# Chunked recurrent attention block followed by a top-two routed expert layer

A Trainium2 kernel in raw Bass, and a series of changes to it. Each change is traced through the code, then its result is given.

The kernel walks eight sequences in four 128-token chunks each, with the sync, Pool, scalar, tensor and vector engines running separate instruction streams that meet only through named semaphores. For each sequence DVE normalises rows into `rowA`, picks two experts per token and writes row positions into `slot`, and Pool scatters the rows into the DRAM tensor `routed` by indirect DMA, counted on `s_scat[c]`. `rowA` holds two sequences by parity, and `slot` is rewritten for every sequence. After the last sequence Pool fills the padding rows from `zrow` under `s_pads`. SP then loads 40 tiles of 256 rows, the engines apply one expert to each, and Pool adds the results into `out` by accumulating DMAs counted on `s_acc`.

## The inputs

The reference program's inputs, by name, type and shape:

~~~text
L0_attn_x: float32 [8, 512, 256]
L0_attn_Wq: float32 [256, 512]
L0_attn_Wk: float32 [256, 512]
L0_attn_Wv: float32 [256, 256]
L0_attn_Wb: float32 [256, 4]
L0_attn_Wg: float32 [256, 256]
L0_attn_Wo: float32 [256, 256]
L0_attn_norm_w: float32 [64]
L0_ffn_router_w: float32 [8, 256]
L0_ffn_w1: float32 [8, 1024, 256]
L0_ffn_w2: float32 [8, 256, 1024]
~~~

## The kernel

This version passes the check below. Parts that the changes do not touch are left out, as marked.

~~~python
import concourse.bass as bass
from concourse import mybir
from contextlib import ExitStack
P = 128
B, N, D = 8, 512, 256
H, DK, DV = 4, 128, 64
E, HID = 8, 1024
T = B * N // P
C = N // P
KC = D // P
KH = HID // P
EPS = 1e-5
PE_TOK = 2 * P
REGION = B * N + PE_TOK
SPARE = E * REGION
ROWS = SPARE + PE_TOK
RW = D + 4
MAXT = 2 * B * N // PE_TOK + E
PADS = 2 * E + 1
LEVELS = 7
W_SCALE = 256.0
H_SCALE = 64.0
PIECE = 2 * E * HID // T
def build(nc, x, wq, wk, wvg, wb, wo, norm_w, router, w1, w2, fconst, iconst, out):
    fp32, fp16, i32 = mybir.dt.float32, mybir.dt.float16, mybir.dt.int32
    ALU, ACT, AX = mybir.AluOpType, mybir.ActivationFunctionType, mybir.AxisListType
    ctx = ExitStack()
    with ctx:
        def sb(name, shape, dt=fp32):
            return ctx.enter_context(nc.sbuf_tensor(name, shape, dt))
        def sem(name):
            return ctx.enter_context(nc.semaphore(name))
        routed = nc.dram_tensor("routed_rows", [ROWS, RW], fp32, kind="Internal").ap()
        table_dram = nc.dram_tensor("tile_table_dram", [P, 2], i32, kind="Internal").ap()
        table_f_dram = nc.dram_tensor("tile_experts_dram", [P, 1], fp32, kind="Internal").ap()
# ... lines 36 to 52 left out
        region = fc[:, 520:528]
        lane = fc[:, 528:529]
        token_id = fc[:, 529:529 + T]
        half_neg = fc[:, 561:577]
# ... lines 57 to 60 left out
        KQ = sb("KQ", [P, 2, H, 2, P])
# ... lines 62 to 66 left out
        AT = KpAT[:, 1, :, :, :]
        Lh = sb("Lh", [P, 2, H, P], fp16)
        Ll = sb("Ll", [P, H, P], fp16)
        X = sb("X", [P, 2, H, P], fp16)
        XT = sb("XT", [P, 2, H, P], fp16)
        Y = sb("Y", [P, H, P], fp16)
        ER = sb("ER", [P, H, P], fp16)
        Z = sb("Z", [P, H, P])
        negI = sb("negI", [P, P], fp16)
        S = sb("S", [P, H, DV])
        R = sb("R", [P, H, DV])
        W = sb("W", [P, H, DV])
# ... lines 79 to 82 left out
        oT = sb("oT", [P, KC, P])
        rowA = sb("rowA", [P, 2 * C, RW])
        xn2T = sb("xn2T", [P, KC, P])
        wst = sb("wst", [P, 2, PIECE])
# ... lines 87 to 108 left out
        slot = sb("slot", [P, 2, C], i32)
        zrow = Z[:, :, :].rearrange("p h n -> p (h n)")[:, 0:RW]
        t8 = [sb(f"t8_{i}", [P, E]) for i in range(8)]
        t8i = sb("t8i", [P, E], i32)
# ... lines 113 to 117 left out
        experts_b = R[:, :, :].rearrange("p h n -> p (h n)")
        xg = rowA[:, :, :].rearrange("p (q a) n -> p q a n", a=2)
        x_f = x_s[:, :, :].rearrange("p c n -> p (c n)").bitcast(fp16).rearrange("p (s k n) -> p s k n", s=4, k=KC)
        xTh, xTl = x_f[:, 0:2, :, :], x_f[:, 2:4, :, :]
# ... lines 122 to 128 left out
        PS = [ctx.enter_context(nc.psum_tensor(f"ps{i}", [P, 512], fp32)) for i in range(8)]
        def heads(ap, n):
            return ap.rearrange("p (h n) -> p h n", h=n)
# ... lines 132 to 207 left out
        s_mv = sem("ln1_variance")
        s_rstd = sem("ln1_rstd")
        s_mv2 = sem("ln2_variance")
        s_rstd2 = sem("ln2_rstd")
        s_xn2 = sem("xn2_ready")
        s_xn2Tp = sem("xn2T_in_psum")
        s_xn2Ts = sem("xn2T_in_sbuf")
        s_lgps = sem("logits_in_psum")
        s_lg = sem("logits_ready")
        s_rd = sem("logit_differences")
        s_rexp = sem("logit_exponentials")
        s_both = sem("expert_masks_ready")
        s_rank = sem("ranks_in_psum")
        s_pos = sem("positions_ready")
        s_slot = sem("slots_ready")
        s_spare = sem("spare_rows_ready")
        s_scat = [sem(f"rows_scattered{c}") for c in range(C)]
        s_tail = sem("tail_tables_ready")
        s_pads = sem("pads_written")
        s_tabd = sem("table_in_dram")
        s_tab = sem("table_loaded")
        s_dve = sem("dve_step")
        s_xg = [sem(f"xg_loaded{q}") for q in range(4)]
        s_gTp = sem("xgT_in_psum")
        s_gTh = sem("xgT_hi_ready")
        s_gTl = sem("xgT_lo_ready")
        s_hps = sem("hidden_in_psum")
        s_gelu = sem("gelu_ready")
        s_hhi = sem("hidden_hi_ready")
        s_hlo = sem("hidden_lo_ready")
        s_yops = sem("expert_out_in_psum")
        s_yrow = sem("expert_rows_ready")
        s_acc = sem("rows_accumulated")
        block = ctx.enter_context(nc.Block())
        def up_to(eng, s, per, t, k):
            b, c = t
            value = b * (per * C) + (per * c + k)
            if not (isinstance(value, int) and value <= 0):
                eng.wait_ge(s, value)
        def hold(eng):
            eng.sem_inc(s_held[eng is pool_engine])
        def before_(t, n):
            return (t[0], t[1] - n)
        def after_(t, n=1):
            return (t[0], t[1] + n)
# ... lines 253 to 258 left out
        def even(ap, lev):
            s = 1 << lev
            return ap.rearrange("p h (n two s) -> p h n two s", two=2, s=s)[:, :, :, 0, :]
        def odd(ap, lev):
            s = 1 << lev
            return ap.rearrange("p h (n two s) -> p h n two s", two=2, s=s)[:, :, :, 1, :]
        def packed(ap, lev):
            return ap.rearrange("p h (n s) -> p h n s", s=1 << lev)
# ... lines 267 to 269 left out
        def col(ap, n):
            return ap.unsqueeze(2).broadcast_to([P, ap.shape[1], n])
        @block.sync
        def _(sp):
            loads = [(fc[:, 0:FCONST], fconst), (mask_in, iconst.rearrange("p a b -> p (a b)")),
# ... lines 275 to 280 left out
                     (normw_s[:, :], norm_w.partition_broadcast(P))]
            sp.dma_start(x_s[:, 0, :], x[0, :, :]).then_inc(s_x[0], 16)
            for dst, src in loads:
                sp.dma_start(dst, src).then_inc(s_const, 16)
            assert len(loads) == CONST_LOADS
            for c in range(1, 3):
                sp.dma_start(x_s[:, c, :], x[c, :, :]).then_inc(s_x[c], 16)
            def store(b, c):
                up_to(sp, s_res, 1, (b, c), 1)
                sp.dma_start(out[bass.ds((b * C + c) * P, P), :], x_s[:, c % C, :]).then_inc(s_x1out[c % C], 16)
            def body(b, par, first, last):
                for c in range(C):
                    up_to(sp, s_wlo, 2, (b, c), 0)
                    for q, src in enumerate((w1, w2)):
                        sp.dma_start(wst[:, q, :], src[bass.ds(b * C + c, 1), :, :].rearrange("a p n -> p (a n)")).then_inc(s_w[q], 16)
                    if not (first and c == 0):
                        store(b, c - 1)
                    if not (last and c >= 1):
                        if not (first and c == 0):
                            sp.wait_ge(s_x1out[(c - 1) % C], b * 16 + (16 if c else 0))
                            up_to(sp, s_xn2, 1, (b, c - 1), 1)
                        d = (c + 3) % C
                        sp.dma_start(x_s[:, d, :], x[bass.ds(b * C + (c + 3), 1), :, :].rearrange("a p n -> p (a n)")).then_inc(s_x[d], 16)
            sequences(sp, body)
            store(B - 1, C - 1)
            sp.wait_ge(s_tail, 1)
            sp.dma_start(table_dram, tab_i[:, :]).then_inc(s_tabd, 16)
            sp.dma_start(table_f_dram, tab_f[:, 0:1]).then_inc(s_tabd, 16)
            sp.wait_ge(s_tabd, 32)
            up_to(sp, s_ops, 1, (B - 1, C - 1), 1)
            sp.dma_start(tab[0:1, :], table_dram.rearrange("p n -> (p n)").unsqueeze(0)).then_inc(s_tab, 16)
            sp.dma_start(experts_b[:, 0:P], table_f_dram.rearrange("p n -> (p n)").partition_broadcast(P)).then_inc(s_tab, 16)
            sp.wait_ge(s_tab, 32)
            sp.wait_ge(s_pads, 16 * PADS)
            for c in range(C):
                sp.wait_ge(s_scat[c], 32 * B + 16)
            def load_rows(i, q):
                row = sp.value_load(tab[0:1, bass.ds(i * 8 + (2 * q + 1), 1)], min_val=0, max_val=SPARE)
                sp.dma_start(xg[:, q % 4, :, :], routed[bass.ds(row, PE_TOK), :].rearrange("(a p) n -> p a n", p=P))\
                    .then_inc(s_xg[q % 4], 16)
            for q in range(3):
                load_rows(0, q)
            def expert_body(i, last):
                for q in range(4):
                    if last and q >= 1:
                        continue
                    value = i * 4 + q
                    if not (isinstance(value, int) and value <= 0):
                        sp.wait_ge(s_yrow, value)
                    load_rows(i, q + 3)
            expert_body(0, False)
            with sp.Fori(1, MAXT // 4 - 1) as i:
                expert_body(i, False)
            expert_body(MAXT // 4 - 1, True)
        @block.gpsimd
        def _(pool):
# ... lines 337 to 339 left out
            def rsqrt(dst, src, n):
                return pool.tensor_tensor(dst, src, half_neg[:, 0:n], ALU.pow)
# ... lines 342 to 344 left out
            def kscale_(t):
                up_to(pool, s_karg, 1, t, 1)
                rsqrt(kscale[:, :], karg[:, :], 2 * H).then_inc(s_kscale, 1)
            def init_inverse(t):
                par = t[1] % 2
                ident_h = ident.unsqueeze(1).broadcast_to([P, H, P])
                up_to(pool, s_z, 1, before_(t, 2), 1)
                hold(pool)
                pool.tensor_copy(X[:, par, :, :], ident_h).then_inc(s_Xi, 1)
                pool.tensor_copy(XT[:, par, :, :], ident_h).then_inc(s_Xi, 1)
            def l_low(t):
                up_to(pool, s_rps, 1, before_(t, 1), 1)
                up_to(pool, s_Lh, 1, t, 1)
                pool.tensor_tensor(Ll[:, :, :], nL, Lh[:, t[1] % 2, :, :], ALU.subtract).then_inc(s_Ll, 1)
# ... lines 359 to 361 left out
            def epilogue2(t):
                up_to(pool, s_mv2, 1, t, 1)
                rsqrt(rstd2[:, :], mv2[:, 1:2], 1).then_inc(s_rstd2, 1)
            def scatter(b, par):
                pool.wait_ge(s_slot, b + 1)
                hold(pool)
                for c in range(C):
                    for k in range(2):
                        pool.indirect_dma_start(
                            out=routed, out_offset=bass.IndirectOffsetOnAxis(ap=slot[:, k, c:c + 1], axis=0),
                            in_=rowA[:, par * C + c, :], in_offset=None).then_inc(s_scat[c], 16)
            ln1((0, 0))
            init_inverse((0, 0))
            kscale_((0, 0))
            l_low((0, 0))
            pool.memset(rowA[:, C:2 * C, :], 0.0).then_inc(s_spare, 1)
            pool.wait_ge(s_spare, 1)
            pool.tensor_scalar(rowA[:, C:2 * C, D + 3], rowA[:, C:2 * C, D + 3], lane, float(B * N), ALU.add, ALU.add).then_inc(s_spare, 1)
            pool.wait_ge(s_spare, 2)
            for c in range(C):
                part = c % 2 * 64
                pool.dma_start(routed[SPARE + 64 * c:SPARE + 64 * (c + 1), :], rowA[part:part + 64, C + c, :]).then_inc(s_scat[c], 16)
            def body(b, par, first, last):
                for c in range(C):
                    t = (b, c)
                    front, epi = not (last and c == C - 1), not (first and c == 0)
                    if epi:
                        epilogue(before_(t, 1))
                    if front:
                        ln1(after_(t))
                        kscale_(after_(t))
                    if epi:
                        epilogue2(before_(t, 1))
                    if front:
                        init_inverse(after_(t))
                    if c == 2 and not first:
                        scatter(b - 1, 1 - par)
                    if front:
                        l_low(after_(t))
            sequences(pool, body)
            epilogue((B - 1, C - 1))
            epilogue2((B - 1, C - 1))
            scatter(B - 1, 1)
            pool.wait_ge(s_tail, 1)
            for e in range(E):
                for a in range(2):
                    pool.indirect_dma_start(
                        out=routed, out_offset=bass.IndirectOffsetOnAxis(ap=pad_idx[:, a, e:e + 1], axis=0),
                        in_=zrow[:, :], in_offset=None).then_inc(s_pads, 16)
            pool.dma_start(out[B * N:B * N + P, :], zrow[:, 0:D]).then_inc(s_pads, 16)
            pool.wait_ge(s_pads, 16 * PADS)
            for c in range(C):
                pool.wait_ge(s_x1out[c], 16 * B)
            def accumulate(i, q):
                pool.wait_ge(s_yrow, i * 4 + (q + 1))
                for a in range(2):
                    value = i * 128 + (32 * q + 16 * a)
                    if not (isinstance(value, int) and value <= 0):
                        pool.wait_ge(s_acc, value)
                    hold(pool)
                    pool.indirect_dma_start(
                        out=out, out_offset=bass.IndirectOffsetOnAxis(ap=yidx[:, q, a:a + 1], axis=0),
                        in_=yrow[:, q % 2, a, :], in_offset=None, compute_op=ALU.add).then_inc(s_acc, 16)
            for q in range(4):
                accumulate(0, q)
            with pool.Fori(1, MAXT // 4) as i:
                for q in range(4):
                    accumulate(i, q)
            pool.wait_ge(s_acc, 32 * MAXT)
        @block.scalar
        def _(act):
            def evac(dst, src, scale=1.0):
                return act.activation(dst, src, ACT.Copy, scale=scale)
            def xnT_evac(t):
                up_to(act, s_qps, 1, before_(t, 1), 1)
# ... lines 437 to 445 left out
            def q_evac(t):
                up_to(act, s_ops, 1, before_(t, 2), 1)
                up_to(act, s_qps, 1, t, 1)
                act.activation(KQ[:, t[1] % 2, :, 1, :], p_q, ACT.Copy,
                               scale=float(DK) ** -0.5).then_inc(s_qs, 1)
            def kT_evac(t):
                up_to(act, s_kTp, 1, t, 1)
                evac(KQ[:, t[1] % 2, :, 0, :], p_kT).then_inc(s_kTs, 1)
# ... lines 454 to 485 left out
            def split_hi(b, c):
                for q in range(2):
                    act.wait_ge(s_w[q], b * (16 * C) + 16 * (c + 1))
                    if q == 0:
                        dst, src = w1_hi[:, bass.ds(b * (C * PIECE) + c * PIECE, PIECE)], wst[:, q, :]
                    else:
                        n = PIECE // D
                        dst = w2_s[:, bass.ds(b * (C * n) + c * n, n), 0, :]
# ... lines 494 to 506 left out
            def body(b, par, first, last):
                for c in range(C):
                    t = (b, c)
                    front, epi = not (last and c == C - 1), not (first and c == 0)
                    nxt, prv = after_(t), before_(t, 1)
                    if front:
                        xnT_evac(nxt)
                    y_evac(t, 1)
                    y_evac(t, 2)
                    if front:
                        k_square(nxt)
                    if epi:
                        oT_evac(prv)
                    y_evac(t, 3)
                    if c == 1 and not first:
                        route_exp(b - 1)
                    if front:
                        q_evac(nxt)
                    y_evac(t, 4)
                    if front:
                        kT_evac(nxt)
                    y_evac(t, 5)
                    if front:
                        tanh_g(nxt)
                    y_evac(t, 6)
                    if epi:
                        xn2T_evac(prv)
                    r_evac(t)
                    if front:
                        l_high(nxt)
                    split_hi(b, c)
                    w_evac(t)
                    o_square(t)
            sequences(act, body)
            last_tile = (B - 1, C - 1)
            oT_evac(last_tile)
            xn2T_evac(last_tile)
            route_exp(B - 1)
            def xT_hi(i, q):
                act.wait_ge(s_gTp, i * 4 + (q + 1))
                if not (isinstance(i, int) and i * 4 + q < 2):
                    act.wait_ge(s_hps, i * 16 + 4 * (q - 1))
                evac(xTh[:, q % 2, :, :], p_gT).then_inc(s_gTh, 1)
            def hidden(i, q):
                for m in range(4):
                    act.wait_ge(s_hps, i * 16 + (4 * q + m + 1))
                    if not (isinstance(i, int) and i * 4 + q < 1):
                        act.wait_ge(s_hlo, i * 16 + (4 * (q - 1) + m + 1))
                    if m == 0 and not (isinstance(i, int) and i * 4 + q < 2):
                        act.wait_ge(s_yops, i * 4 + (q - 1))
                    act.activation(hf[:, m, :], p_h[m][:, :], ACT.Gelu, scale=1.0 / W_SCALE).then_inc(s_gelu, 1)
# ... lines 558 to 563 left out
            def expert_body(i, last):
                for q in range(4):
                    if not (last and q >= 2):
                        xT_hi(i, q + 2)
                    if not (last and q == 3):
                        hidden(i, q + 1)
            expert_body(0, False)
            with act.Fori(1, MAXT // 4 - 1) as i:
                expert_body(i, False)
            expert_body(MAXT // 4 - 1, True)
        @block.tensor
        def _(pe):
            def mm(dst, lhsT, rhs, start=True, stop=True, **kw):
                return pe.matmul(dst, lhsT, rhs, start=start, stop=stop, **kw)
# ... lines 578 to 609 left out
            def vg_proj(t, k):
                up_to(pe, s_kp, 1, t, 1)
                last = mm(p_kv, xnT[:, k, :], wvg_s[:, k, :], k == 0, k == KC - 1)
                if k == KC - 1:
                    last.then_inc(s_vgps, 1)
            def gram(t, a, ranked=None):
                up_to(pe, s_kTs, 1, t, 1)
                up_to(pe, s_qs, 1, t, 1)
# ... lines 618 to 726 left out
            def body(b, par, first, last):
                for c in range(C):
                    t = (b, c)
                    front, epi = not (last and c == C - 1), not (first and c == 0)
                    nxt, prv = after_(t), before_(t, 1)
                    y_make(t, 0)
                    if front:
                        xnT_make(nxt)
                    p_make(t)
                    y_make(t, 1)
                    if front:
                        beta_proj(nxt)
                        k_proj(nxt, 0)
                    x_make(t, 1)
                    if front:
                        k_proj(nxt, 1)
                    y_make(t, 2)
                    if epi:
                        oT_make(prv, nxt if front else t)
                    if front:
                        q_proj(nxt, 0)
                    x_make(t, 2)
                    if front:
                        q_proj(nxt, 1)
                    y_make(t, 3)
                    if epi:
                        wo_make(prv)
                    x_make(t, 3)
                    if c == 2 and not first:
                        up_to(pe, s_xnTs, 1, nxt, 1)
                        rank(b - 1)
                    if front:
                        k_transposes(nxt)
                    y_make(t, 4)
                    if front:
                        vg_proj(nxt, 0)
                    x_make(t, 4)
                    if front:
                        vg_proj(nxt, 1)
                    y_make(t, 5)
                    if epi:
                        xn2T_make(prv, (par * C + c - 1) % (2 * C))
                    out_state(t, not front)
                    x_make(t, 5)
                    if front:
                        gram(nxt, 0)
                    y_make(t, 6)
                    if epi:
                        logits_make(prv)
                    x_make(t, 6)
                    if front:
                        gram(nxt, 1, b if c == 2 and not first else None)
                    residual_make(t)
                    correction_make(t)
                    w_make(t)
                    state_make(t)
                    out_chunk(t)
# ... lines 784 to 802 left out
            def expert_of(i, q):
                return pe.value_load(tab[0:1, bass.ds(i * 8 + 2 * q, 1)], min_val=0, max_val=E - 1)
# ... lines 805 to 838 left out
            def expert_body(i, last):
                for q in range(4):
                    if not (last and q >= 2):
                        xT_make(i, q + 2)
                    if not (last and q == 3):
                        up(i, q + 1)
                    down(i, q)
# ... lines 846 to 850 left out
        def _(dve):
            class Own:
                base, n = 0, 0
            def step(ins):
                Own.n += 1
                ins.then_inc(s_dve, 1)
            def settled():
                dve.wait_ge(s_dve, Own.base + Own.n)
            def link(ins):
                step(ins)
                settled()
            def ln1_stats(t):
# ... lines 863 to 866 left out
                link(dve.bn_aggr(mv[:, :], st6[:, :]))
                dve.tensor_scalar(mv[:, 1:2], mv[:, 1:2], EPS, None, ALU.add).then_inc(s_mv, 1)
            def ln1(t):
                up_to(dve, s_rstd, 1, t, 1)
# ... lines 871 to 873 left out
            def k_norm(t):
# ... lines 875 to 877 left out
                step(dve.tensor_scalar(karg[:, H:2 * H], eb[:, :], 1.0, None, ALU.add))
                link(dve.tensor_scalar(ks[:, H:2 * H], ks[:, 0:H], 1e-12, None, ALU.add))
                dve.tensor_tensor(karg[:, 0:H], ks[:, H:2 * H], karg[:, H:2 * H], ALU.mult).then_inc(s_karg, 1)
            def k_prime(t):
                up_to(dve, s_ops, 1, before_(t, 2), 1)
                up_to(dve, s_kscale, 1, t, 1)
                dve.tensor_tensor(Kp[:, t[1] % 2, :, :], p_kv.rearrange("p (h n) -> p h n", h=H),
                                  col(kscale[:, 0:H], DK), ALU.mult).then_inc(s_kp, 1)
# ... lines 886 to 904 left out
            def level_zero_t(t):
                up_to(dve, s_Xi, 2, t, 2)
                up_to(dve, s_Lh, 1, t, 1)
                hold(dve)
                par = t[1] % 2
                dve.copy_predicated(odd(XT[:, par, :, :], 0), level_mask(0, 1, H), odd(Lh[:, par, :, :], 0))
            def level_zero(t):
                up_to(dve, s_yps, 7, t, 1)
                hold(dve)
                dve.copy_predicated(even(X[:, t[1] % 2, :, :], 0), level_mask(0, 0, H), packed(p_y, 0)).then_inc(s_xup, 1)
            def level_update(t, lev):
                up_to(dve, s_xps, 6, t, lev)
                hold(dve)
                par = t[1] % 2
                dve.copy_predicated(even(X[:, par, :, :], lev), level_mask(lev, 0, H), packed(p_x, lev))
                dve.copy_predicated(odd(XT[:, par, :, :], lev), level_mask(lev, 1, H), packed(p_xt, lev)).then_inc(s_xup, 1)
# ... lines 921 to 928 left out
            def state(t):
                up_to(dve, s_ops, 1, t, 1)
                if t[1] < C - 1:
                    dve.wait_ge(s_ups, t[0] * (C - 1) + (t[1] + 1))
                    dve.tensor_tensor(S[:, :, :], S[:, :, :], p_u, ALU.add).then_inc(s_s, 1)
                else:
                    dve.memset(S[:, :, :], 0.0).then_inc(s_s, 1)
            def o_scale(t):
                up_to(dve, s_osq, 1, t, 1)
                link(dve.tensor_reduce(osum[:, :], osq[:, :, :], AX.X, ALU.add))
                dve.tensor_scalar(oarg[:, :], osum[:, :], 1.0 / DV, EPS, ALU.mult, ALU.add).then_inc(s_oarg, 1)
            def o_norm(t):
                up_to(dve, s_ors, 1, t, 1)
                up_to(dve, s_oTp, 1, before_(t, 1), 1)
                link(dve.tensor_tensor(osq[:, :, :], p_o, col(ors[:, :], DV), ALU.mult))
                dve.tensor_tensor(oo[:, :, :], osq[:, :, :], gs[:, t[1] % 2, :, :], ALU.mult).then_inc(s_on, 1)
            def residual(t):
                up_to(dve, s_wops, 1, t, 1)
                s_ = t[1] % C
                dve.tensor_tensor(x_s[:, s_, :], x_s[:, s_, :], p_wo, ALU.add).then_inc(s_res, 1)
                up_to(dve, s_res, 1, t, 1)
                link(dve.bn_stats(st6b[:, :], x_s[:, s_, :]))
                hold(dve)
                link(dve.bn_aggr(mv2[:, :], st6b[:, :]))
                dve.tensor_scalar(mv2[:, 1:2], mv2[:, 1:2], EPS, None, ALU.add).then_inc(s_mv2, 1)
            def ln2(t, row, scattered):
                if scattered is not None:
                    dve.wait_ge(s_scat[t[1] % C], scattered)
                up_to(dve, s_rstd2, 1, t, 1)
                dve.tensor_scalar(rowA[:, row, 0:D], x_s[:, t[1] % C, :], mv2[:, 0:1], rstd2[:, 0:1],
                                  ALU.subtract, ALU.mult).then_inc(s_xn2, 1)
            def logits_copy(t):
                up_to(dve, s_lgps, 1, t, 1)
                dve.tensor_copy(logits[:, t[1] % C, :], p_lg).then_inc(s_lg, 1)
            def split_lo(b, c):
                for q in range(2):
                    dve.wait_ge(s_whi, b * (2 * C) + (2 * c + q + 1))
                    if q == 0:
                        at = bass.ds(b * (C * PIECE) + c * PIECE, PIECE)
                        lo, hi, src = w1_lo[:, at], w1_hi[:, at], wst[:, q, :]
                    else:
                        n = PIECE // D
                        at = bass.ds(b * (C * n) + c * n, n)
                        lo, hi, src = w2_s[:, at, 1, :], w2_s[:, at, 0, :], wst[:, q, :].rearrange("p (m n) -> p m n", n=D)
                    dve.scalar_tensor_tensor(lo, src, W_SCALE, hi, ALU.mult, ALU.subtract).then_inc(s_wlo, 1)
            def route_masks(b, par):
                diff, ex, a0, a1, a2, a3 = r8[0:6]
                m1, tm, m2, ssum, g1, g2, g2s, tm2, gd = r1
                rows = rowA[:, par * C:(par + 1) * C, :]
                pref_c = pref.unsqueeze(1).broadcast_to([P, C, E])
                dve.wait_ge(s_lg, b * C + C)
                step(dve.tensor_reduce(m1[:, :], logits[:, :, :], AX.X, ALU.max))
                yield
                dve.tensor_tensor(diff[:, :, :], logits[:, :, :], col(m1[:, :], E), ALU.subtract).then_inc(s_rd, 1)
                yield
                dve.wait_ge(s_rd, b + 1)
                step(dve.scalar_tensor_tensor(a0[:, :, :], diff[:, :, :], 0.0, pref_c, ALU.is_equal, ALU.mult))
                yield
                step(dve.tensor_reduce(tm[:, :], a0[:, :, :], AX.X, ALU.max))
                yield
                step(dve.tensor_tensor(first[:, :, :], a0[:, :, :], col(tm[:, :], E), ALU.is_equal))
                step(dve.tensor_scalar(rows[:, :, D + 2], tm[:, :], -1.0, float(E), ALU.mult, ALU.add))
                yield
                step(dve.scalar_tensor_tensor(a1[:, :, :], first[:, :, :], -1e30, diff[:, :, :], ALU.mult, ALU.add))
                yield
                step(dve.tensor_reduce(m2[:, :], a1[:, :, :], AX.X, ALU.max))
                yield
                step(dve.tensor_tensor(a2[:, :, :], a1[:, :, :], col(m2[:, :], E), ALU.is_equal))
                yield
                step(dve.tensor_tensor(a3[:, :, :], a2[:, :, :], pref_c, ALU.mult))
                yield
                step(dve.tensor_reduce(tm2[:, :], a3[:, :, :], AX.X, ALU.max))
                yield
                step(dve.tensor_tensor(second[:, :, :], a3[:, :, :], col(tm2[:, :], E), ALU.is_equal))
                yield
                dve.tensor_tensor(both[:, :, :], first[:, :, :], second[:, :, :], ALU.add).then_inc(s_both, 1)
                dve.wait_ge(s_rexp, b + 1)
                step(dve.tensor_reduce(ssum[:, :], ex[:, :, :], AX.X, ALU.add))
                step(dve.tensor_tensor(a0[:, :, :], ex[:, :, :], second[:, :, :], ALU.mult))
                yield
                step(dve.tensor_reduce(g2[:, :], a0[:, :, :], AX.X, ALU.add))
                step(dve.reciprocal(g1[:, :], ssum[:, :]))
                yield
                step(dve.tensor_tensor(g2s[:, :], g2[:, :], g1[:, :], ALU.mult))
                yield
                step(dve.tensor_tensor(rows[:, :, D + 1], g1[:, :], g2s[:, :], ALU.subtract))
                step(dve.tensor_copy(rows[:, :, D], g2s[:, :]))
                step(dve.tensor_copy(rows[:, :, D + 3], fc[:, bass.ds(b * C + 529, C)]))
                yield
            def route_slots(b, scattered):
                dve.wait_ge(s_rank, b + 1)
                step(dve.tensor_copy(rbase[:, 0, :], run[:, :]))
                for c in range(C):
                    yield
                    dst = rbase[:, c + 1, :] if c < C - 1 else run[:, :]
                    step(dve.tensor_tensor(dst, rbase[:, c, :], p_tot[:, c * E:(c + 1) * E], ALU.add))
                yield
                dve.tensor_tensor(pos[:, :, :], rbase[:, :, :], p_rank.rearrange("p (c e) -> p c e", c=C), ALU.add).then_inc(s_pos, 1)
                yield
                dve.wait_ge(s_pos, b + 1)
                for k, m in enumerate((first, second)):
                    step(dve.tensor_tensor(r8[6 + k][:, :, :], pos[:, :, :], m[:, :, :], ALU.mult))
                yield
                for k in range(2):
                    step(dve.tensor_reduce(r1[k][:, :], r8[6 + k][:, :, :], AX.X, ALU.add))
                yield
                for c in range(C):
                    dve.wait_ge(s_scat[c], scattered)
                step(dve.tensor_copy(slot[:, 0, :], r1[0][:, :]))
                dve.tensor_copy(slot[:, 1, :], r1[1][:, :]).then_inc(s_slot, 1)
                yield
            def on(gen):
                if gen is not None:
                    settled()
                    next(gen, None)
            def all_of(gen):
                for _ in gen:
                    settled()
            dve.wait_ge(s_const, 16 * CONST_LOADS)
            dve.wait_ge(s_init, 2)
            step(dve.tensor_scalar(negI[:, :], ident, -1.0, None, ALU.mult))
            step(dve.tensor_scalar(before_neg, before, -1.0, None, ALU.mult))
            step(dve.tensor_scalar(normw_s[:, :], normw_s[:, :], 0.5, None, ALU.mult))
            step(dve.tensor_copy(mask_s[:, :, :].rearrange("p a b -> p (a b)"), mask_in))
            link(dve.tensor_copy(run[:, :], region))
# ... lines 1054 to 1061 left out
            def body(b, par, first_, last_):
                gen = None
                for c in range(C):
                    t = (b, c)
                    front, epi = not (last_ and c == C - 1), not (first_ and c == 0)
                    nxt, prv = after_(t), before_(t, 1)
                    if c == 1 and not first_:
                        gen = route_masks(b - 1, 1 - par)
                    if front:
                        ln1_stats(nxt)
                    level_zero_t(t)
                    level_zero(t)
                    on(gen)
                    if epi:
                        o_scale(prv)
                    if front:
                        ln1(nxt)
                    on(gen)
                    r_make(t)
                    on(gen)
                    level_update(t, 1)
                    on(gen)
                    if epi:
                        o_norm(prv)
                    on(gen)
                    level_update(t, 2)
                    if front:
                        k_norm(nxt)
                    on(gen)
                    level_update(t, 3)
                    if front:
                        k_prime(nxt)
                    if c == 2 and not first_:
                        gen = route_slots(b - 1, (b - 1) * 32 + 16)
                    on(gen)
                    if epi:
                        residual(prv)
                    on(gen)
                    level_update(t, 4)
                    on(gen)
                    if epi:
                        if c == 0:
                            ln2(prv, (par * C + c - 1) % (2 * C), None)
                        else:
                            ln2(prv, par * C + c - 1, None if first_ else (b - 1) * 32 + 16)
                    on(gen)
                    level_update(t, 5)
                    on(gen)
                    if front:
                        v_gate(nxt)
                    on(gen)
                    level_update(t, 6)
                    on(gen)
                    if front:
                        masked_gram(nxt, 0)
                        on(gen)
                        masked_gram(nxt, 1)
                    on(gen)
                    correct(t)
                    if epi:
                        logits_copy(prv)
                    on(gen)
                    split_lo(b, c)
                    on(gen)
                    state(t)
                    if gen is not None:
                        all_of(gen)
                        gen = None
            start = Own.n
            body(0, 0, True, False)
            per_seq = OWN_PER_SEQ
            first_n = Own.n
            with dve.Fori(0, (B - 2) // 2) as pair:
                for n, par in enumerate((1, 0)):
                    Own.base, Own.n = pair * (2 * per_seq) + (first_n + n * per_seq), 0
                    body(pair * 2 + (1 + n), par, False, False)
                    assert Own.n == per_seq, Own.n
            Own.base, Own.n = first_n + (B - 2) * per_seq, 0
            body(B - 1, 1, False, True)
            last_tile = (B - 1, C - 1)
            o_scale(last_tile)
            o_norm(last_tile)
            residual(last_tile)
            ln2(last_tile, 2 * C - 1, None)
            logits_copy(last_tile)
            all_of(route_masks(B - 1, 1))
            all_of(route_slots(B - 1, 32 * (B - 1) + 16))
            cnt, ntf, cum, prev, ge, oneh, rw, tmp = t8
            settled()
            step(dve.memset(zrow[:, 0:D + 3], 0.0))
            step(dve.tensor_scalar(zrow[:, D + 3:D + 4], lane, float(B * N), None, ALU.add))
            link(dve.tensor_tensor(cnt[:, :], run[:, :], region, ALU.subtract))
            for a in range(2):
                step(dve.tensor_scalar(pad_idx[:, a, :], run[:, :], lane, float(a * P), ALU.add, ALU.add))
            link(dve.tensor_scalar(t8i[:, :], cnt[:, :], float(PE_TOK - 1), None, ALU.add))
            link(dve.tensor_scalar(t8j[:, :], t8i[:, :], PE_TOK.bit_length() - 1, None, ALU.arith_shift_right))
            link(dve.tensor_copy(ntf[:, :], t8j[:, :]))
            link(dve.tensor_tensor_scan(cum[:, :], ones[:, 0:E], ntf[:, :], 0.0, ALU.mult, ALU.add))
            link(dve.tensor_tensor(prev[:, :], cum[:, :], ntf[:, :], ALU.subtract))
            link(dve.tensor_scalar(ge[:, :], cum[:, :], lane, None, ALU.is_le))
            step(dve.tensor_scalar(oneh[:, 0:1], ge[:, 0:1], -1.0, 1.0, ALU.mult, ALU.add))
            step(dve.tensor_tensor(oneh[:, 1:E], ge[:, 0:E - 1], ge[:, 1:E], ALU.subtract))
            link(dve.tensor_scalar(rw[:, :], prev[:, :], lane, -float(PE_TOK), ALU.subtract, ALU.mult))
            link(dve.tensor_tensor(tmp[:, :], rw[:, :], region, ALU.add))
            link(dve.tensor_tensor(rw[:, :], tmp[:, :], oneh[:, :], ALU.mult))
            step(dve.tensor_reduce(tab_f[:, 0:1], ge[:, 0:E - 1], AX.X, ALU.add))
            link(dve.tensor_reduce(cnt[:, 0:1], rw[:, :], AX.X, ALU.add))
            link(dve.scalar_tensor_tensor(tab_f[:, 1:2], ge[:, E - 1:E], float(SPARE), cnt[:, 0:1], ALU.mult, ALU.add))
            dve.tensor_copy(tab_i[:, :], tab_f[:, :]).then_inc(s_tail, 1)
            def xT_lo(i, q):
                dve.wait_ge(s_gTh, i * 4 + (q + 1))
                dve.tensor_tensor(xTl[:, q % 2, :, :], p_gT, xTh[:, q % 2, :, :], ALU.subtract).then_inc(s_gTl, 1)
            def hidden_lo(i, q):
                for m in range(4):
                    dve.wait_ge(s_hhi, i * 16 + (4 * q + m + 1))
                    two = slice(2 * m, 2 * m + 2)
                    dve.scalar_tensor_tensor(hlo[:, q % 2, two, :], hf[:, m, :].rearrange("p (m n) -> p m n", m=2), H_SCALE,
                                             hhi[:, q % 2, two, :], ALU.mult, ALU.subtract).then_inc(s_hlo, 1)
            def rows_out(i, q):
                if not (isinstance(i, int) and i * 4 + q < 2):
                    dve.wait_ge(s_acc, i * 128 + 32 * (q - 1))
                w, par = xg[:, q, :, :], q % 2
                step(dve.tensor_copy(yidx[:, q, :], w[:, :, D + 3]))
                step(dve.tensor_scalar(gsel[:, par, :], w[:, :, D + 2], experts_b[:, bass.ds(i * 4 + q, 1)],
                                       1.0 / (W_SCALE * H_SCALE), ALU.is_equal, ALU.mult))
                settled()
                link(dve.tensor_tensor(gsel[:, par, :], gsel[:, par, :], w[:, :, D + 1], ALU.mult))
                link(dve.scalar_tensor_tensor(gate[:, par, :], w[:, :, D], 1.0 / (W_SCALE * H_SCALE), gsel[:, par, :],
                                              ALU.mult, ALU.add))
                dve.wait_ge(s_yops, i * 4 + (q + 1))
                for a in range(2):
                    step(dve.tensor_scalar(yrow[:, par, a, :], p_yo[a][:, 0, :], gate[:, par, a:a + 1],
                                           None, ALU.mult))
                settled()
                for a in range(2):
                    last = dve.scalar_tensor_tensor(yrow[:, par, a, :], p_yo[a][:, 1, :], gate[:, par, a:a + 1],
                                                    yrow[:, par, a, :], ALU.mult, ALU.add)
                last.then_inc(s_yrow, 1)
            dve.wait_ge(s_xg[0], 16)
            xT_lo(0, 0)
            xT_lo(0, 1)
            hidden_lo(0, 0)
            def expert_body(i, last):
                for q in range(4):
                    if not (last and q >= 2):
                        xT_lo(i, q + 2)
                    if not (last and q == 3):
                        hidden_lo(i, q + 1)
                    rows_out(i, q)
            before_experts = Own.base + Own.n
            expert_body(0, False)
            per_body = Own.base + Own.n - before_experts
            with dve.Fori(1, MAXT // 4 - 1) as i:
                Own.base, Own.n = i * per_body + before_experts, 0
                expert_body(i, False)
            Own.base, Own.n = before_experts + (MAXT // 4 - 1) * per_body, 0
            expert_body(MAXT // 4 - 1, True)
FCONST = 577
CONST_LOADS = 9
OWN_PER_SEQ = 73
def constants():
    import numpy as np
    f = np.zeros((P, FCONST), np.float32)
    j, i = np.arange(P)[:, None], np.arange(P)[None, :]
    f[:, 0:128] = j == i
    f[:, 128:256] = j <= i
    f[:, 256:384] = j < i
    f[:, 384:512] = 1.0
    f[:, 512:520] = E - np.arange(E)
    f[:, 520:528] = REGION * np.arange(E)
    f[:, 528] = np.arange(P)
    f[:, 529:529 + T] = P * np.arange(T)[None, :] + j
    f[:, 561:577] = -0.5
    m = np.zeros((P, 2 * LEVELS, 64), np.int32)
# ... lines 1236 to 1241 left out
def kernel(**inputs):
# ... lines 1243 to 1259 left out
    args = [nc.dram_tensor(k, a.shape, mybir.dt.from_np(a.dtype), kind="ExternalInput").ap() for k, a in arrays.items()]
    out = nc.dram_tensor("out", (B * N + P, D), mybir.dt.float32, kind="ExternalOutput").ap()
# ... lines 1262 to 1265 left out
~~~

## The check

Each version is built for the chip and then run in the instruction-level simulator with its race detector on. The run must end, and the outputs must be finite and agree with the reference within bounds. A version can fail by a data race (a PSUM bank conflict among them), a semaphore race, a deadlock, NaN or inf, wrong values, a read of memory that it has not written, or a refusal by the build. The simulator fills memory that was never written with NaN and refuses most reads of bytes that still belong to an earlier tile.

## Change 1, to the kernel above

~~~diff
--- before.py
+++ after.py
@@ -16,7 +16,7 @@
 ROWS = SPARE + PE_TOK
 RW = D + 4
 MAXT = 2 * B * N // PE_TOK + E
-PADS = 2 * E + 1
+PADS = 2 * E + 2 + 1
 LEVELS = 7
 W_SCALE = 256.0
 H_SCALE = 64.0
@@ -220,7 +220,6 @@
         s_rank = sem("ranks_in_psum")
         s_pos = sem("positions_ready")
         s_slot = sem("slots_ready")
-        s_spare = sem("spare_rows_ready")
         s_scat = [sem(f"rows_scattered{c}") for c in range(C)]
         s_tail = sem("tail_tables_ready")
         s_pads = sem("pads_written")
@@ -313,7 +312,7 @@
             sp.wait_ge(s_tab, 32)
             sp.wait_ge(s_pads, 16 * PADS)
             for c in range(C):
-                sp.wait_ge(s_scat[c], 32 * B + 16)
+                sp.wait_ge(s_scat[c], 32 * B)
             def load_rows(i, q):
                 row = sp.value_load(tab[0:1, bass.ds(i * 8 + (2 * q + 1), 1)], min_val=0, max_val=SPARE)
                 sp.dma_start(xg[:, q % 4, :, :], routed[bass.ds(row, PE_TOK), :].rearrange("(a p) n -> p a n", p=P))\
@@ -374,13 +373,6 @@
             init_inverse((0, 0))
             kscale_((0, 0))
             l_low((0, 0))
-            pool.memset(rowA[:, C:2 * C, :], 0.0).then_inc(s_spare, 1)
-            pool.wait_ge(s_spare, 1)
-            pool.tensor_scalar(rowA[:, C:2 * C, D + 3], rowA[:, C:2 * C, D + 3], lane, float(B * N), ALU.add, ALU.add).then_inc(s_spare, 1)
-            pool.wait_ge(s_spare, 2)
-            for c in range(C):
-                part = c % 2 * 64
-                pool.dma_start(routed[SPARE + 64 * c:SPARE + 64 * (c + 1), :], rowA[part:part + 64, C + c, :]).then_inc(s_scat[c], 16)
             def body(b, par, first, last):
                 for c in range(C):
                     t = (b, c)
@@ -408,6 +400,8 @@
                     pool.indirect_dma_start(
                         out=routed, out_offset=bass.IndirectOffsetOnAxis(ap=pad_idx[:, a, e:e + 1], axis=0),
                         in_=zrow[:, :], in_offset=None).then_inc(s_pads, 16)
+            for a in range(2):
+                pool.dma_start(routed[SPARE + a * P:SPARE + (a + 1) * P, :], zrow[:, :]).then_inc(s_pads, 16)
             pool.dma_start(out[B * N:B * N + P, :], zrow[:, 0:D]).then_inc(s_pads, 16)
             pool.wait_ge(s_pads, 16 * PADS)
             for c in range(C):
@@ -1092,7 +1086,7 @@
                     if front:
                         k_prime(nxt)
                     if c == 2 and not first_:
-                        gen = route_slots(b - 1, (b - 1) * 32 + 16)
+                        gen = route_slots(b - 1, None if isinstance(b, int) and b == 1 else (b - 1) * 32)
                     on(gen)
                     if epi:
                         residual(prv)
@@ -1103,7 +1097,7 @@
                         if c == 0:
                             ln2(prv, (par * C + c - 1) % (2 * C), None)
                         else:
-                            ln2(prv, par * C + c - 1, None if first_ else (b - 1) * 32 + 16)
+                            ln2(prv, par * C + c - 1, None if isinstance(b, int) and b <= 1 else (b - 1) * 32)
                     on(gen)
                     level_update(t, 5)
                     on(gen)
@@ -1142,10 +1136,10 @@
             o_scale(last_tile)
             o_norm(last_tile)
             residual(last_tile)
-            ln2(last_tile, 2 * C - 1, None)
+            ln2(last_tile, 2 * C - 1, 32 * (B - 2))
             logits_copy(last_tile)
             all_of(route_masks(B - 1, 1))
-            all_of(route_slots(B - 1, 32 * (B - 1) + 16))
+            all_of(route_slots(B - 1, 32 * (B - 1)))
             cnt, ntf, cum, prev, ge, oneh, rw, tmp = t8
             settled()
             step(dve.memset(zrow[:, 0:D + 3], 0.0))
~~~

The change drops the early spare-row writes and `s_spare`, writes those rows from `zrow` under `s_pads`, and takes 16 off the `s_scat` thresholds. Two things are to be checked: whether every `s_scat[c]` wait, including any given `None`, still covers the scatters that read `slot` and `rowA`, and whether the spare rows of `routed` have landed, with the right contents, before `load_rows` reads them.

`s_scat[c]` now starts at 0 and gains 32 per `scatter`. In body `b`, `route_slots` waits for `(b - 1) * 32`, the full count of sequences 0 to `b - 2`; `scatter(b - 1, 1 - par)` cannot add to it yet, because it waits on `s_slot`. DVE's `b` is an int only in body 0, which makes no `route_slots` call, and in body 7, so `None` never reaches that wait.

For `c` of 1 to 3, `ln2` gets `None` in body 0 only, where rows 0 to 2 are new; later its row is new (body 1) or was last scattered for sequence `b - 2`, within the count. Once `scatter(b - 1, 1 - par)` can add to that semaphore, `route_slots` of the same body has already made DVE wait for this count. At `c` of 0 the row is new or belonged to sequence `b - 3`, covered by the preceding body's `route_slots`. After the loop, 192 was already met in body 7, 224 covers sequences 0 to 6, and SP's 256 covers all eight.

`zrow` is settled before `s_tail`, with zeros and `lane + B * N`. After waiting on `s_tail`, Pool issues 16 indirect DMAs, two of 128 spare rows and one to `out`: 19, equal to `PADS`. SP's wait for 304 therefore puts all 256 spare rows in place before `load_rows`.

Verdict: it passes the check.

Result: the version passed the check.

## Change 2, to the kernel above

This one passes the check and is taken as given; a later change starts from it.

~~~diff
--- before.py
+++ after.py
@@ -1032,8 +1032,9 @@
                 for k in range(2):
                     step(dve.tensor_reduce(r1[k][:, :], r8[6 + k][:, :, :], AX.X, ALU.add))
                 yield
-                for c in range(C):
-                    dve.wait_ge(s_scat[c], scattered)
+                if scattered is not None:
+                    for c in range(C):
+                        dve.wait_ge(s_scat[c], scattered)
                 step(dve.tensor_copy(slot[:, 0, :], r1[0][:, :]))
                 dve.tensor_copy(slot[:, 1, :], r1[1][:, :]).then_inc(s_slot, 1)
                 yield
~~~

## Change 3, to the kernel above

~~~diff
--- before.py
+++ after.py
@@ -313,7 +313,7 @@
             sp.wait_ge(s_tab, 32)
             sp.wait_ge(s_pads, 16 * PADS)
             for c in range(C):
-                sp.wait_ge(s_scat[c], 32 * B + 16)
+                sp.wait_ge(s_scat[c], 32 * B)
             def load_rows(i, q):
                 row = sp.value_load(tab[0:1, bass.ds(i * 8 + (2 * q + 1), 1)], min_val=0, max_val=SPARE)
                 sp.dma_start(xg[:, q % 4, :, :], routed[bass.ds(row, PE_TOK), :].rearrange("(a p) n -> p a n", p=P))\
~~~

The change lowers the sync engine's wait on each `s_scat[c]` before the expert phase from `32 * B + 16` to `32 * B`. Two things are to be checked: whether `s_scat[c]` at `32 * B` means that both last-sequence scatters of chunk `c` have landed in `routed`, and whether the wait on `s_pads` orders before `load_rows` any write to `routed` that the `s_scat` waits leave uncovered.

Pool adds 16 to each `s_scat[c]` for a spare-row DMA and 32 in each of eight sequences, 272 in all. After sequence 6 the count is 240, so 256 needs only 16 of the 32 increments from the last sequence's two scatters. Taken alone, the lowered wait leaves one transfer's worth of writes to `routed` per chunk uncovered.

SP first executes `sp.wait_ge(s_pads, 16 * PADS)`. Sixteen indirect DMAs and the zeroing of `out[B * N:B * N + P, :]` count on `s_pads`, 17 * 16 = 272, so every increment is needed. Pool issues all 17 after `scatter(B - 1, 1)`. The Trainium skill's page "DMA: Bandwidth & Descriptors" states that Pool's DMAs have one software queue, that descriptors start in order on each engine's queue, that all 16 engines post a +1 for each such DMA, and that this +1 lands only after every earlier write from that engine.

At 272 each of the 16 engines has therefore landed its share of the last scatters, and their own increments too. `s_scat[c]` already stands at 272 when the lowered wait is reached. `load_rows` reads complete rows, and its writes to `rowA` through `xg` follow the scatters' reads.

Verdict: it passes the check.

Result: the version passed the check.

## Change 4, on top of change 1

~~~diff
--- before.py
+++ after.py
@@ -408,11 +408,11 @@
                 pool.wait_ge(s_x1out[c], 16 * B)
             def accumulate(i, q):
                 pool.wait_ge(s_yrow, i * 4 + (q + 1))
+                value = i * 128 + 32 * q
+                if not (isinstance(value, int) and value <= 0):
+                    pool.wait_ge(s_acc, value)
+                hold(pool)
                 for a in range(2):
-                    value = i * 128 + (32 * q + 16 * a)
-                    if not (isinstance(value, int) and value <= 0):
-                        pool.wait_ge(s_acc, value)
-                    hold(pool)
                     pool.indirect_dma_start(
                         out=out, out_offset=bass.IndirectOffsetOnAxis(ap=yidx[:, q, a:a + 1], axis=0),
                         in_=yrow[:, q % 2, a, :], in_offset=None, compute_op=ALU.add).then_inc(s_acc, 16)
@@ -1026,8 +1026,9 @@
                 for k in range(2):
                     step(dve.tensor_reduce(r1[k][:, :], r8[6 + k][:, :, :], AX.X, ALU.add))
                 yield
-                for c in range(C):
-                    dve.wait_ge(s_scat[c], scattered)
+                if scattered is not None:
+                    for c in range(C):
+                        dve.wait_ge(s_scat[c], scattered)
                 step(dve.tensor_copy(slot[:, 0, :], r1[0][:, :]))
                 dve.tensor_copy(slot[:, 1, :], r1[1][:, :]).then_inc(s_slot, 1)
                 yield
@@ -1202,13 +1203,9 @@
                     if not (last and q == 3):
                         hidden_lo(i, q + 1)
                     rows_out(i, q)
-            before_experts = Own.base + Own.n
             expert_body(0, False)
-            per_body = Own.base + Own.n - before_experts
             with dve.Fori(1, MAXT // 4 - 1) as i:
-                Own.base, Own.n = i * per_body + before_experts, 0
                 expert_body(i, False)
-            Own.base, Own.n = before_experts + (MAXT // 4 - 1) * per_body, 0
             expert_body(MAXT // 4 - 1, True)
 FCONST = 577
 CONST_LOADS = 9
~~~

The change waits on `s_acc` once per tile in `accumulate`, guards the `s_scat` waits against `None`, and drops the `Own.base` and `Own.n` resets around the expert loop. Two things are to be checked: whether `settled()` waits for the current iteration's `s_dve` count inside and after the `Fori`, and whether the two accumulating DMAs of one tile never add to the same row of `out`.

`settled()` waits for `s_dve` to reach `Own.base + Own.n`, now a plain number when the instruction is emitted. `rows_out` makes six counted steps, so one `expert_body` adds 24. Let X be the count after `expert_body(0, False)`. The `Fori` body is emitted once, and its first `settled()` waits for X + 2. That is right for `i` of 1. For `i` of 2 the count due is X + 26, while X + 2 was passed a trip earlier. The last body starts from X + 24, though eight trips added 192.

Real rows of one tile name distinct tokens. Padding rows repeat `lane + B * N` in both halves, so a tile with more than 128 of them lets its two unseparated DMAs add to one row past `B * N`. Their gate columns are zero, so only a zero could be lost.

The stale count breaks whatever the routing: at `i` of 2, `q` of 0, DVE writes `gsel` by `ALU.is_equal`, `settled()` passes at once, and the `ALU.mult` reads `gsel`. The Trainium skill's page "VectorE: DVE Perf Modes" says the pipeline drain does not make such a read safe.

Verdict: it fails with a data race.

Result: the version failed with a data race.

~~~text
RaceCondition: Single-core race (core 0)
READ(gsel) without proper synchronization with prior op WRITE(gsel) which is DVE instruction #1846, but this READ is only synchronized with DVE instructions through #1837.
Prior Instruction I-12380 : DVE TensorScalarPtr out=[dt.float32@gsel_set:[[4, 128], [1, 2]]] in=[dt.float32@rowA_set+258:[[2080, 128], [260, 2]], dt.float32@R_set:R[DVE_tmp_12383][[256, 128], [1, 1]], 0.00006103515625] op0=AluOpType.is_equal reverse0=False op1=AluOpType.mult reverse1=False apply_transpose=False is_tensor_scalar_addr=False is_scalar_tensor_tensor=False is_tensor_tensor_scan=False negate_second_output=False  update:S[dve_step]++1
[cut]
~~~

## Change 5, on top of change 2

~~~diff
--- before.py
+++ after.py
@@ -1093,7 +1093,7 @@
                     if front:
                         k_prime(nxt)
                     if c == 2 and not first_:
-                        gen = route_slots(b - 1, (b - 1) * 32 + 16)
+                        gen = route_slots(b - 1, None if isinstance(b, int) and b == 1 else (b - 1) * 32)
                     on(gen)
                     if epi:
                         residual(prv)
~~~

The change lowers the in-loop `route_slots` threshold from `(b - 1) * 32 + 16` to `(b - 1) * 32`, with `None` for an integer `b` of 1. Two things are to be checked: whether that count means earlier scatters have finished with `slot` before it is rewritten, and whether the `ln2` call without a wait writes its `rowA` row only after every DMA reading that row has finished.

DVE's `b` in the pair loop is a loop value, so `None` is not chosen at `b` of 1: the wait is for 0 and passes at once. No scatter has used `slot` by then. At `b` of 2 the wait is for 32, while the spare-row DMA and `scatter(0, ...)` make 48, so a transfer may still use `slot`. That is a fault, one sequence later.

The `ln2` without a wait, at `b` of 2 and `c` of 0, writes row 7, which the chunk 3 spare-row DMA reads from `rowA[part:part + 64, C + c, :]`. The wait for 16 that covered it was the one in `route_slots` at `b` of 1. This fault also lies in body 2.

An earlier one is met at `b` of 1. The slots are published at `c` of 2 with the spare-row DMAs of chunks 2 and 3 unconfirmed, and Pool may issue `scatter(0, ...)`. At `c` of 3 `ln2` waits for `s_scat[2]` at 16 before writing row 6, which the chunk 2 spare-row DMA reads. The two scatters add 32 to the same semaphore, so their increments can help satisfy the wait while that DMA is still reading.

Verdict: it fails with a semaphore race.

Result: the version failed with a semaphore race.

~~~text
SemaphoreRace: DVE (I-10864) waits for semaphore $179 rows_scattered2 >= 16, which can be met by Pool (I-611) (incremented it to 16) and also by Pool (I-748) (incremented it to 48): on hardware the wait may pass after either.
~~~

## Change 6, on top of change 1

This one passes the check and is taken as given; later changes start from it.

~~~diff
--- before.py
+++ after.py
@@ -1026,8 +1026,9 @@
                 for k in range(2):
                     step(dve.tensor_reduce(r1[k][:, :], r8[6 + k][:, :, :], AX.X, ALU.add))
                 yield
-                for c in range(C):
-                    dve.wait_ge(s_scat[c], scattered)
+                if scattered is not None:
+                    for c in range(C):
+                        dve.wait_ge(s_scat[c], scattered)
                 step(dve.tensor_copy(slot[:, 0, :], r1[0][:, :]))
                 dve.tensor_copy(slot[:, 1, :], r1[1][:, :]).then_inc(s_slot, 1)
                 yield
~~~

## Change 7, on top of change 6

~~~diff
--- before.py
+++ after.py
@@ -16,7 +16,7 @@
 ROWS = SPARE + PE_TOK
 RW = D + 4
 MAXT = 2 * B * N // PE_TOK + E
-PADS = 2 * E + 2 + 1
+PADS = 2 * E + 1
 LEVELS = 7
 W_SCALE = 256.0
 H_SCALE = 64.0
~~~

The change sets `PADS` to `2 * E + 1` instead of `2 * E + 2 + 1`, which lowers both waits on `s_pads`. Two things are to be checked: whether `s_pads` at `16 * PADS` means all padding and spare rows of `routed` have landed before `load_rows` reads them, and whether the zeroing of `out[B * N:B * N + P, :]` has landed before `accumulate` adds to those rows.

After waiting on `s_tail`, Pool issues the transfers counted on `s_pads` in this order: 16 indirect DMAs of padding rows, two DMAs of 128 spare rows, and one that zeroes `out[B * N:B * N + P, :]`. That makes 19 transfers and a full count of 304. With `PADS` at `2 * E + 1`, SP's `sp.wait_ge(s_pads, 16 * PADS)` asks for 272. Any 272 of the 304 increments satisfy it, so it can pass with two whole transfers outstanding, or with a few engines behind on many. The later wait for `s_scat[c]` at `32 * B` counts the scatters, which are other transfers.

The zeroing of `out` is the last of the 19, and Pool's own wait before `accumulate` uses the same 272. It too can pass before the zeros have landed, and an accumulating DMA may then add to unwritten rows. `accumulate` first needs `s_yrow`, which follows the row loads, so this second fault acts later.

The break is SP's wait: `load_rows` can read padding or spare rows of `routed` before they are written. In the version it starts from, the first 18 of these transfers are what fills those rows, so the read returns memory without valid contents.

Verdict: it fails with a semaphore race.

Result: the version failed with a semaphore race.

~~~text
SemaphoreRace: SP (I-372) waits for semaphore $181 pads_written >= 272, which can be met by Pool (I-977) (incremented it to 16), Pool (I-980) (incremented it to 32), Pool (I-983) (incremented it to 48), Pool (I-986) (incremented it to 64), Pool (I-989) (incremented it to 80), Pool (I-992) (incremented it to 96), Pool (I-995) (incremented it to 112), Pool (I-998) (incremented it to 128), Pool (I-1001) (incremented it to 144), Pool (I-1004) (incremented it to 160), Pool (I-1007) (incremented it to 176), Pool (I-1010) (incremented it to 192), Pool (I-1013) (incremented it to 208), Pool (I-1016) (incremented it to 224), Pool (I-1019) (incremented it to 240), Pool (I-1022) (incremented it to 256), Pool (I-1023) (incremented it to 272) and also by Pool (I-983) (incremented it to 48), Pool (I-986) (incremented it to 64), Pool (I-989) (incremented it to 80), Pool (I-992) (incremented it to 96), Pool (I-995) (incremented it to 112), Pool (I-998) (incremented it to 128), Pool (I-1001) (incremented it to 144), Pool (I-1004) (incremented it to 160), Pool (I-1007) (incremented it to 176), Pool (I-1010) (incremented it to 192), Pool (I-1013) (incremented it to 208), Pool (I-1016) (incremented it to 224), Pool (I-1019) (incremented it to 240), Pool (I-1022) (incremented it to 256), Pool (I-1023 [cut]
~~~
